# Filler matmuls on the Tensor engine in the attention bodies that are not "filling" ones and in the late expert quads

A Trainium2 kernel in raw Bass, reviewed for correctness before it was run.

## The reference

~~~python
import numpy as np
import jax
import jax.numpy as jnp
def _softmax(x, axis=-1):
    return jax.nn.softmax(x, axis=axis)
def _gelu(x):
    return jax.nn.gelu(x, approximate=True)
def _silu(x):
    return jax.nn.silu(x)
def _sigmoid(x):
    return jax.nn.sigmoid(x)
def _layernorm(x, axis=-1, eps=1e-05):
    m = jnp.mean(x, axis=axis, keepdims=True)
    v = jnp.var(x, axis=axis, keepdims=True)
    return (x - m) / jnp.sqrt(v + eps)
def _scatter_add(tgt, idx, src, axis=0):
    return tgt.at[idx].add(src)
def _segment_sum(src, seg, n):
    return jax.ops.segment_sum(src, seg, n)
kernel_name = 'mk_xattn_ffn_d1_seqx_r8_1ece05'
def setup_inputs(seed: int=0):
    np.random.seed(seed)
    _w = jnp.asarray
    def _rec_inputs():
        import jax
        import jax.numpy as jnp
        _rk = jax.random.key(seed)
        x = 7.22e-05 + 1 * jax.random.normal(jax.random.fold_in(_rk, 1), (16, 256, 128), jnp.float32)
        _lenS = 256 - jax.random.randint(jax.random.fold_in(_rk, 7), (16,), 0, max(1, 256 // 4) + 1, jnp.int32)
        _lenS2 = 64 - jax.random.randint(jax.random.fold_in(_rk, 8), (16,), 0, max(1, 64 // 4) + 1, jnp.int32)
        _ctx_768P = jax.random.normal(jax.random.fold_in(_rk, 11), (16, 16, 96), jnp.float32)
        _ctx_768c = jax.random.dirichlet(jax.random.fold_in(_rk, 511), 0.3 * jnp.ones((16,), jnp.float32), (16, 64))
        _ctx_768t = jnp.einsum('bsk,bkd->bsd', _ctx_768c, _ctx_768P)
        _ctx_768t = _ctx_768t * jax.lax.rsqrt(jnp.mean(jnp.square(_ctx_768t)) + 1e-12) * 0.953939
        ctx_768 = -0.000191848 + 0.999787 * (_ctx_768t + 0.3 * jax.random.normal(jax.random.fold_in(_rk, 611), (16, 64, 96), jnp.float32))
        return (x, ctx_768)
    x, ctx_768 = _rec_inputs()
    def _L0_xattn_setup():
        import math
        import jax, jax.numpy as jnp
        import numpy as np
        B, SQ, SKV = (4, 256, 256)
        D_EMBED, D_CROSS, D_ATT, N_HEADS = (128, 96, 128, 16)
        D_HEAD = D_ATT // N_HEADS
        def _split_heads(t):
            b, s, _ = t.shape
            return t.reshape(b, s, N_HEADS, D_HEAD).transpose(0, 2, 1, 3)
        key = jax.random.key(seed)
        ks = jax.random.split(key, 10)
        s_e = 1.0 / math.sqrt(D_EMBED)
        s_c = 1.0 / math.sqrt(D_CROSS)
        s_a = 1.0 / math.sqrt(D_ATT)
        return {'x': jax.random.normal(ks[0], (B, SQ, D_EMBED), jnp.float32), 'y': jax.random.normal(ks[1], (B, SKV, D_CROSS), jnp.float32), 'Wq': jax.random.normal(ks[2], (D_EMBED, D_ATT), jnp.float32) * s_e, 'bq': jax.random.normal(ks[3], (D_ATT,), jnp.float32) * 0.01, 'Wk': jax.random.normal(ks[4], (D_CROSS, D_ATT), jnp.float32) * s_c, 'bk': jax.random.normal(ks[5], (D_ATT,), jnp.float32) * 0.01, 'Wv': jax.random.normal(ks[6], (D_CROSS, D_ATT), jnp.float32) * s_c, 'bv': jax.random.normal(ks[7], (D_ATT,), jnp.float32) * 0.01, 'Wo': jax.random.normal(ks[8], (D_ATT, D_EMBED), jnp.float32) * s_a, 'bo': jax.random.normal(ks[9], (D_EMBED,), jnp.float32) * 0.01}
    _L0_xattn_all = _L0_xattn_setup()
    _L0_xattn_in = {k: v for k, v in _L0_xattn_all.items() if k in ('Wq', 'bq', 'Wk', 'bk', 'Wv', 'bv', 'Wo', 'bo')}
    del _L0_xattn_all
    def _L0_ffn_setup():
        import jax, jax.numpy as jnp
        import numpy as np
        from jax import lax
        HIDDEN = 128
        INTER = 64
        E = 64
        K = 6
        G = 8
        TG = 4
        NSH = 2
        ISH = INTER * NSH
        def _moe_forward(hidden_states, gate_w, gate_bias, eg_w, eu_w, ed_w, sg_w, su_w, sd_w):
            B, S, H = hidden_states.shape
            x = hidden_states.reshape(-1, H)
            T = x.shape[0]
            shared = jax.nn.silu(x @ sg_w.T) * (x @ su_w.T) @ sd_w.T
            logits = x @ gate_w.T
            scores = jax.nn.sigmoid(logits) + gate_bias
            group_scores = scores.reshape(T, G, E // G).max(axis=-1)
            _, sel_groups = lax.top_k(group_scores, TG)
            group_mask = jnp.zeros((T, G), scores.dtype).at[jnp.arange(T)[:, None], sel_groups].set(1.0)
            mask = jnp.repeat(group_mask, E // G, axis=1)
            masked_scores = scores * mask
            topk_w, topk_i = lax.top_k(masked_scores, K)
            topk_w = topk_w / (topk_w.sum(axis=-1, keepdims=True) + 1e-08)
            comb = jnp.zeros((T, E), x.dtype).at[jnp.arange(T)[:, None], topk_i].add(topk_w)
            h = jax.nn.silu(jnp.einsum('th,eih->eti', x, eg_w)) * jnp.einsum('th,eih->eti', x, eu_w)
            routed = jnp.einsum('eti,ehi,te->th', h, ed_w, comb)
            return (shared + routed).reshape(B, S, H)
        key = jax.random.key(seed)
        ks = jax.random.split(key, 9)
        s = 0.02
        return {'hidden_states': jax.random.normal(ks[0], (1, 128, HIDDEN), jnp.float32), 'gate_w': jax.random.normal(ks[1], (E, HIDDEN), jnp.float32) * s, 'gate_bias': jnp.zeros((E,), jnp.float32), 'eg_w': jax.random.normal(ks[2], (E, INTER, HIDDEN), jnp.float32) * s, 'eu_w': jax.random.normal(ks[3], (E, INTER, HIDDEN), jnp.float32) * s, 'ed_w': jax.random.normal(ks[4], (E, HIDDEN, INTER), jnp.float32) * s, 'sg_w': jax.random.normal(ks[5], (ISH, HIDDEN), jnp.float32) * s, 'su_w': jax.random.normal(ks[6], (ISH, HIDDEN), jnp.float32) * s, 'sd_w': jax.random.normal(ks[7], (HIDDEN, ISH), jnp.float32) * s}
    _L0_ffn_all = _L0_ffn_setup()
    _L0_ffn_in = {k: v for k, v in _L0_ffn_all.items() if k in ('gate_w', 'gate_bias', 'eg_w', 'eu_w', 'ed_w', 'sg_w', 'su_w', 'sd_w')}
    del _L0_ffn_all
    return {'x': x, 'ctx_768': ctx_768, 'L0_xattn_Wq': _L0_xattn_in['Wq'], 'L0_xattn_bq': _L0_xattn_in['bq'], 'L0_xattn_Wk': _L0_xattn_in['Wk'], 'L0_xattn_bk': _L0_xattn_in['bk'], 'L0_xattn_Wv': _L0_xattn_in['Wv'], 'L0_xattn_bv': _L0_xattn_in['bv'], 'L0_xattn_Wo': _L0_xattn_in['Wo'], 'L0_xattn_bo': _L0_xattn_in['bo'], 'L0_ffn_gate_w': _L0_ffn_in['gate_w'], 'L0_ffn_gate_bias': _L0_ffn_in['gate_bias'], 'L0_ffn_eg_w': _L0_ffn_in['eg_w'], 'L0_ffn_eu_w': _L0_ffn_in['eu_w'], 'L0_ffn_ed_w': _L0_ffn_in['ed_w'], 'L0_ffn_sg_w': _L0_ffn_in['sg_w'], 'L0_ffn_su_w': _L0_ffn_in['su_w'], 'L0_ffn_sd_w': _L0_ffn_in['sd_w']}
def reference(x, ctx_768, L0_xattn_Wq, L0_xattn_bq, L0_xattn_Wk, L0_xattn_bk, L0_xattn_Wv, L0_xattn_bv, L0_xattn_Wo, L0_xattn_bo, L0_ffn_gate_w, L0_ffn_gate_bias, L0_ffn_eg_w, L0_ffn_eu_w, L0_ffn_ed_w, L0_ffn_sg_w, L0_ffn_su_w, L0_ffn_sd_w):
    import jax
    import jax.numpy as jnp
    def _L0_xattn_ref(x, y, Wq, bq, Wk, bk, Wv, bv, Wo, bo):
        import math
        import jax, jax.numpy as jnp
        import numpy as np
        B, SQ, SKV = (4, 256, 256)
        D_EMBED, D_CROSS, D_ATT, N_HEADS = (128, 96, 128, 16)
        D_HEAD = D_ATT // N_HEADS
        def _split_heads(t):
            b, s, _ = t.shape
            return t.reshape(b, s, N_HEADS, D_HEAD).transpose(0, 2, 1, 3)
        q = _split_heads(x @ Wq + bq)
        k = _split_heads(y @ Wk + bk)
        v = _split_heads(y @ Wv + bv)
        scale = 1.0 / math.sqrt(D_HEAD)
        scores = jnp.einsum('bhqd,bhkd->bhqk', q, k) * scale
        weights = jax.nn.softmax(scores, axis=-1)
        out = jnp.einsum('bhqk,bhkd->bhqd', weights, v)
        out = out.transpose(0, 2, 1, 3).reshape(x.shape[0], x.shape[1], D_ATT)
        return out @ Wo + bo
    def _L0_ffn_ref(hidden_states, gate_w, gate_bias, eg_w, eu_w, ed_w, sg_w, su_w, sd_w):
        import jax, jax.numpy as jnp
        import numpy as np
        from jax import lax
        HIDDEN = 128
        INTER = 64
        E = 64
        K = 6
        G = 8
        TG = 4
        NSH = 2
        ISH = INTER * NSH
        def _moe_forward(hidden_states, gate_w, gate_bias, eg_w, eu_w, ed_w, sg_w, su_w, sd_w):
            B, S, H = hidden_states.shape
            x = hidden_states.reshape(-1, H)
            T = x.shape[0]
            shared = jax.nn.silu(x @ sg_w.T) * (x @ su_w.T) @ sd_w.T
            logits = x @ gate_w.T
            scores = jax.nn.sigmoid(logits) + gate_bias
            group_scores = scores.reshape(T, G, E // G).max(axis=-1)
            _, sel_groups = lax.top_k(group_scores, TG)
            group_mask = jnp.zeros((T, G), scores.dtype).at[jnp.arange(T)[:, None], sel_groups].set(1.0)
            mask = jnp.repeat(group_mask, E // G, axis=1)
            masked_scores = scores * mask
            topk_w, topk_i = lax.top_k(masked_scores, K)
            topk_w = topk_w / (topk_w.sum(axis=-1, keepdims=True) + 1e-08)
            comb = jnp.zeros((T, E), x.dtype).at[jnp.arange(T)[:, None], topk_i].add(topk_w)
            h = jax.nn.silu(jnp.einsum('th,eih->eti', x, eg_w)) * jnp.einsum('th,eih->eti', x, eu_w)
            routed = jnp.einsum('eti,ehi,te->th', h, ed_w, comb)
            return (shared + routed).reshape(B, S, H)
        return _moe_forward(hidden_states, gate_w, gate_bias, eg_w, eu_w, ed_w, sg_w, su_w, sd_w)
    x = x + _L0_xattn_ref(_layernorm(x, axis=-1), ctx_768, L0_xattn_Wq, L0_xattn_bq, L0_xattn_Wk, L0_xattn_bk, L0_xattn_Wv, L0_xattn_bv, L0_xattn_Wo, L0_xattn_bo)
    x = x + _L0_ffn_ref(_layernorm(x, axis=-1), L0_ffn_gate_w, L0_ffn_gate_bias, L0_ffn_eg_w, L0_ffn_eu_w, L0_ffn_ed_w, L0_ffn_sg_w, L0_ffn_su_w, L0_ffn_sd_w)
    return x
_drawn_inputs = setup_inputs
def setup_inputs(seed=0):
    import zlib
    import numpy as np
    out = dict(_drawn_inputs(seed))
    spreads = {'L0_ffn_gate_bias': (0.0, 0.8)}
    factors = {'L0_xattn_bq': 8.0,
     'L0_xattn_bk': 8.0,
     'L0_xattn_bv': 6.351,
     'L0_xattn_bo': 5.77,
     'L0_ffn_gate_w': 8.0,
     'L0_ffn_eg_w': 8.0,
     'L0_ffn_eu_w': 8.0,
     'L0_ffn_ed_w': 8.0,
     'L0_ffn_sg_w': 8.0,
     'L0_ffn_su_w': 8.0,
     'L0_ffn_sd_w': 8.0}
    for name, (base, spread) in spreads.items():
        noise = np.random.default_rng([zlib.crc32(name.encode()), seed]).standard_normal(out[name].shape)
        drawn = base * np.exp(spread * noise) if base else spread * noise
        out[name] = jnp.asarray(drawn.astype(out[name].dtype))
    for name, factor in factors.items():
        out[name] = (out[name] * factor).astype(out[name].dtype)
    return out
~~~

## The kernel before

This version passed the check below.

Parts that the change does not touch are left out, as marked.

~~~python
from contextlib import ExitStack
import numpy as np
import concourse.bass as bass
from concourse import mybir
F32 = mybir.dt.float32
BF16 = mybir.dt.bfloat16
I32 = mybir.dt.int32
U32 = mybir.dt.uint32
ALU = mybir.AluOpType
ACT = mybir.ActivationFunctionType
AX = mybir.AxisListType
P = 128
B = 16
TPB = 2
TOK = TPB * P
KV = 64
D = 128
DC = 96
NH = 16
DH = D // NH
HP = NH // 2
VW = 32
RG = 4
HR = NH // RG
CHUNK = 2 * TOK
E = 64
INTER = 64
G = 8
TOPK = 6
QUAD = 4
SLOTS = 4
YS_SLOTS = 4
U = P // 2
MOST_OPENED = TOK // U
HALVES = P // U
PAGES = (E + B * TOK * TOPK // U) // HALVES
NQ = PAGES // QUAD
EXPERT = D
PC = D + 1
FILL = B * TOK * TOPK // P // B
FIRST_FILL = PAGES % FILL
FILLS = PAGES // FILL
FILLS_AHEAD = 1 + (E // HALVES - FIRST_FILL) // FILL + 1
FIRST_SUM = (E // HALVES + FILL) // QUAD + 4
STORE_BEHIND = SLOTS + 2
FIRST_STORE = FIRST_SUM + 2 * TPB + STORE_BEHIND
SHARED_EARLY = 8
SHARED_LATE = B - 2
SCALE = 1.0 / float(np.sqrt(DH))
EPS = 1e-5
BIG = 3.0e38
TAKEN = -1.0e38
ROUTE_STEPS = 18
PLACE_STEPS = 30
VBUFS = 3
X_PIECES = ((0, 1), (1, 2), (2, 4), (4, 8), (8, 12), (12, 16))
CTX_PIECES = ((0, 1), (1, 2), (2, 6), (6, 16))
UPFRONT = 5
MADE = 8
POWER_AFTER = {}
def build(nc, x, ctx_cols, wq, bq, wk, bk, wv, bv, wo, bo, gate_cols, gate_bias, expert_gu, expert_d, shared_gu, shared_d, out, pages, results):
    with ExitStack() as ctx:
        def sb(name, shape, dt=F32):
            return ctx.enter_context(nc.sbuf_tensor(name, shape, dt))
        def ps(name, cols):
            return ctx.enter_context(nc.psum_tensor(name, [P, cols], F32))
        def sem(name):
            return ctx.enter_context(nc.semaphore(name))
        bank_s = ps("bank_s", RG * CHUNK)
        bank_q = ps("bank_q", 512)
        bank_o = ps("bank_o", 512)
        bank_r = ps("bank_r", 512)
        bank_w = ps("bank_w", 512)
        chunk = [bank_s[:, c * CHUNK:(c + 1) * CHUNK] for c in range(RG)]
        xt_ps = [bank_s[:, i * 512:(i + 1) * 512] for i in range(2)]
        gu_ps = [bank_s[:, i * 512:(i + 1) * 512] for i in range(2, 4)]
        w_gu = sb("w_gu", [P, E, 2 * INTER])
        w_d = sb("w_d", [HALVES * INTER, E, D])
        sgu_t = sb("sgu_t", [D, 2 * P])
        sg_t, su_t = sgu_t[:, 0:P], sgu_t[:, P:2 * P]
        sd_t = sb("sd_t", [P, D])
        x_all = sb("x_all", [P, B * TOK])
        xb = sb("xb", [P, B * TPB, D])
        ident = sb("ident", [P, P])
        before = sb("before", [P, P])
        before_h = sb("before_h", [P, P], BF16)
        ones_h = sb("ones_h", [P, P], BF16)
        head_mask = sb("head_mask", [P, NH])
        mask_r = sb("mask_r", [P, HR])
        below = sb("below", [P, HR])
        half_mask = sb("half_mask", [P, 2])
        iota_e = sb("iota_e", [P, E])
        zeros = sb("zeros", [P, E])
        wq_s = sb("wq_s", [D, D])
        wk_s = sb("wk_s", [DC, D])
        wv_s = sb("wv_s", [DC, D])
        wo_s = sb("wo_s", [D, D])
        bq_s = sb("bq_s", [D, 1])
        bqs_s = sb("bqs_s", [D, 1])
        bk_s = sb("bk_s", [D, 1])
        bv_s = sb("bv_s", [D, 1])
        bv_rep = sb("bv_rep", [D, P])
        bo_s = sb("bo_s", [P, D])
        bias_s = sb("bias_s", [P, TPB, D])
        gw_t = sb("gw_t", [D, E])
        gb_s = sb("gb_s", [P, E])
        gb_half = sb("gb_half", [P, E])
        bkm_s = sb("bkm_s", [P, HR])
        minus_half = sb("minus_half", [P, 2 * TPB])
        empty = sb("empty", [P, FILL, PC])
        st1 = sb("st1", [P, TPB, 6])
        mv = sb("mv", [P, 2 * TPB, 2])
        mv1, mv2 = mv[:, 0:TPB, :], mv[:, TPB:, :]
        ve = sb("ve", [P, 2 * TPB])
        nmr = [sb(f"nmr{i}", [P, 2 * TPB]) for i in range(2)]
        rstd = [sb(f"rstd{i}", [P, 2 * TPB]) for i in range(2)]
        st2 = sb("st2", [P, TPB, 6])
        xn = sb("xn", [P, TPB, D])
        xn_t = sb("xn_t", [P, TOK])
        q_t = [sb(f"q_t{i}", [P, TOK]) for i in range(2)]
        k_exp = [sb(f"k_exp{i}", [P, HR * KV]) for i in range(2)]
        v_s = [sb(f"v_s{i}", [P, HP, VW]) for i in range(VBUFS)]
        minus_max = sb("minus_max", [P, TPB, P])
        q_less = [sb(f"q_less{u}", [P, TOK]) for u in range(2)]
        p_t = sb("p_t", [P, RG, CHUNK])
        o_raw = sb("o_raw", [P, 2, TOK])
        rsum = sb("rsum", [P, TPB * NH])
        o_s = sb("o_s", [P, TPB * NH, DH])
        o_t = sb("o_t", [P, TOK])
        xn2 = [sb(f"xn2_{i}", [P, TPB, D]) for i in range(2)]
        sig = sb("sig", [P, TPB, E])
        score = sb("score", [P, TPB, E])
        grp = sb("grp", [P, TPB, G + 4])
        grp_top = sb("grp_top", [P, TPB, 8])
        grp_rep = sb("grp_rep", [P, TPB, G + 4])
        msk = sb("msk", [P, TPB, E + 2])
        msk_rep = sb("msk_rep", [P, TPB, E + 2])
        top = sb("top", [P, TPB, 8])
        top_at = sb("top_at", [P, TPB, 8], U32)
        wsum = sb("wsum", [P, TPB])
        weight = sb("weight", [P, B * TPB, TOPK])
        chosen = sb("chosen", [P, TPB, E], BF16)
        ranks = sb("ranks", [P, TPB + 1, E])
        fill = sb("fill", [P, E])
        base2 = sb("base2", [P, E])
        next_page = [sb(f"next_page{t}", [P, E]) for t in range(TPB)]
        rank = sb("rank", [P, TPB, E])
        filled_to = sb("filled_to", [P, E])
        full = sb("full", [P, E])
        opens = sb("opens", [P, E])
        first = sb("first", [P, E])
        jump = sb("jump", [P, E])
        jumped = sb("jumped", [P, TPB, E])
        row = sb("row", [P, TPB, E])
        move = sb("move", [P, E])
        picked = sb("picked", [P, TOPK, E])
        expert_f = sb("expert_f", [P, TPB, TOPK])
        place = sb("place", [P, TPB, TOPK])
        place_i = sb("place_i", [P, B * TPB, TOPK], I32)
        pg_all = sb("pg", [P, SLOTS * QUAD, PC])
        pg = [pg_all[:, j * QUAD:(j + 1) * QUAD, :] for j in range(SLOTS)]
        payload = [buf.rearrange("p (t k) c -> p t k c", t=TPB)
                   for buf in (sb("payload", [P, TPB * TOPK, PC])[:, :, :], pg_all[:, 0:TPB * TOPK, :])]
# ... lines 164 to 207 left out
        gu_lower, gu_upper, d_lower, d_upper = sem("gu_lower"), sem("gu_upper"), sem("d_lower"), sem("d_upper")
        sh_in, sh_silu, sh_ready, sh_done, sh_added = sem("sh_in"), sem("sh_silu"), sem("sh_ready"), sem("sh_done"), sem("sh_added")
        sh_bank, sh_out = (bank_r, bank_w), (bank_q, bank_o)
        ys_in = [sem(f"ys_in{j}") for j in range(YS_SLOTS)]
        added, summed, out_done = sem("added"), sem("summed"), sem("out_done")
# ... lines 213 to 229 left out
        FIRST_BODY, BODIES_END = -3, B + 3
# ... lines 231 to 485 left out
                    normalise_x(b + 3, side)
            body(FIRST_BODY)
            act.wait_ge(dve_made, 2)
            act.wait_ge(values_zeroed, VBUFS)
            body(FIRST_BODY + 1)
            for b in range(FIRST_BODY + 2, BODIES_END):
                body(b)
            def page_x(q):
                act.wait_ge(pxt_done, q + 1)
                copy(pxt[q % 2][:, :], xt_ps[q % 2]).then_inc(pxt_ready, 1)
            def page_result(q):
                j = q % SLOTS
                act.wait_ge(y_done, q + 1)
                if q >= SLOTS:
                    act.wait_ge(y_out[j], 16 * (q // SLOTS))
                copy(y_s[j][:, :, :], y_ps[q % 2][:, :].rearrange("p (g h) -> p g h", g=QUAD)).then_inc(y_ready, 1)
            upper_experts = {}
            def fetch_gu_upper(q):
                act.wait_ge(packed, q + 1)
                v = nc.values_load(expert_i[q % SLOTS][U:U + 1, 0:1], engines=(mybir.EngineType.Activation,), min_val=0,
                                   max_val=E ** QUAD - 1,
                                   skip_runtime_bounds_check_because="it packs four results of max_index over E experts")
                upper_experts[q] = [(v // E ** g) % E for g in range(QUAD)]
                if q >= 2:
                    act.wait_ge(gu_done, q - 1)
                for g, e in enumerate(upper_experts[q]):
                    copied = copy(gu_now[q % 2][:, g, 1, :], w_gu[:, bass.ds(e, 1), :].rearrange("p e i -> p (e i)"))
                copied.then_inc(gu_upper, 1)
            def fetch_d_upper(q):
                if q >= 3:
                    act.wait_ge(y_done, q - 2)
                for g, e in enumerate(upper_experts.pop(q)):
                    copied = copy(d_now[q % 3][INTER:2 * INTER, g, :],
                                  w_d[INTER:2 * INTER, bass.ds(e, 1), :].rearrange("p e h -> p (e h)"))
                copied.then_inc(d_upper, 1)
            def quad(q):
                act.wait_ge(gu_done, q + 1)
                if q > 0:
                    act.wait_ge(h_ready, HALVES * q)
                act.activation(s_act[:, :, :, :].rearrange("p g h t -> p (g h t)"), gu_ps[q % 2][0:INTER, :], ACT.Silu).then_inc(act_ready, 1)
                if q + 1 < NQ:
                    page_x(q + 1)
                if q == 0:
                    fetch_d_upper(0)
                    fetch_gu_upper(2)
                    fetch_d_upper(1)
                else:
                    page_result(q - 1)
                    if q == 1:
                        fetch_d_upper(2)
                    if q + 2 < NQ:
                        fetch_gu_upper(q + 2)
                        fetch_d_upper(q + 2)
            def shared(b):
                act.wait_ge(sh_in, b + 1)
                if b >= 2:
                    act.wait_ge(sh_ready, b - 1)
                act.activation(sh_act[b % 2][:, :], sh_bank[b % 2][:, 0:TOK], ACT.Silu).then_inc(sh_silu, 1)
            for b in range(SHARED_LATE):
                shared(b)
            act.wait_ge(experts_in, 48 * B)
            page_x(0)
            fetch_gu_upper(0)
            fetch_gu_upper(1)
            for b in range(SHARED_LATE, B):
                shared(b)
            for q in range(NQ):
                quad(q)
            page_result(NQ - 1)
        @block.vector
        def _(dve):
            dve.memset(empty[:, :, :], 0.0).then_inc(empty_ready, 1)
            dve.wait_ge(made, MADE)
            dve.memset(fill[:, :], 0.0)
            dve.memset(ones_h[:, :], 1.0)
            for g in range(QUAD):
                dve.memset(digit[:, g:g + 1], float(E ** g))
            for j in range(2):
                dve.memset(h_t[j][:, :, :, :], 0.0).then_inc(h_zeroed, 1)
            dve.memset(minus_max[:, :, :], 0.0)
            for r in range(RG):
                rows = slice(r * VW, (r + 1) * VW)
                dve.tensor_copy(below[rows, :].rearrange("p (u v) -> p u v", u=2),
                                ident[rows, r * VW:(r + 1) * VW].rearrange("p (u s) -> p u s", u=2)[:, :, 0:2])
            for u in range(2):
                dve.tensor_reduce(mask_r[:, 2 * u:2 * u + 2], head_mask[:, :].rearrange("p (r u v) -> p u v r", r=RG, u=2)[:, 1 - u, :, :],
                                  AX.X, ALU.add).then_inc(masks_made, 1)
            dve.wait_ge(masks_made, 2)
            for u in range(2):
                dve.tensor_tensor(half_mask[:, u:u + 1], mask_r[:, 2 - 2 * u:3 - 2 * u], mask_r[:, 3 - 2 * u:4 - 2 * u], ALU.add)
            dve.memset(next_page[1][:, :], float(E)).then_inc(dve_made, 1)
            def x_tile(i):
                return xb[:, bass.ds(i, 1), :].rearrange("p t h -> p (t h)")
            def stats(n, t, st, st_done):
                dve.bn_stats(st[:, t, :], x_tile(TPB * n + t)).then_inc(st_done, 1)
            def aggregate(st, mv, mv_done):
                for t in range(TPB):
                    dve.bn_aggr(mv[:, t, :], st[:, t, :]).then_inc(mv_done, 1)
            def maxima(b, j):
                dve.tensor_reduce(minus_max[:, j, :].rearrange("p (r u s) -> p r u s", r=RG, u=2)[:, :, :, 0:2],
                                  bank_s[:, :].rearrange("p (r t u v k) -> p r t u v k", r=RG, t=TPB, u=2, k=KV)[:, :, j, :, :, :], AX.X,
                                  ALU.max, negate=True).then_inc(mx_done, 1)
            def routing(n, fillers):
                at = {}
                def chained(name, ins):
                    at[name] = len(at) + 1
                    ins.then_inc(route, 1)
                def after(name):
                    dve.wait_ge(route, n * ROUTE_STEPS + at[name])
                def filler():
                    if fillers:
                        fillers.pop(0)()
                dve.wait_ge(sig_ready, n + 1)
                chained("score", dve.scalar_tensor_tensor(out=score[:, :, :], in0=sig[:, :, :], scalar=0.5,
                                                          in1=gb_half[:, :].unsqueeze(1).to_broadcast([P, TPB, E]),
                                                          op0=ALU.mult, op1=ALU.add))
                after("score")
                chained("groups", dve.tensor_reduce(grp[:, :, 0:G], score[:, :, :].rearrange("p t (g e) -> p t g e", g=G),
                                                    AX.X, ALU.max))
                after("groups")
                filler()
                for t in range(TPB):
                    chained(("top_groups", t), dve.max(grp_top[:, t, :], grp[:, t, :]))
                filler()
                after(("top_groups", 1))
                filler()
                for t in range(TPB):
                    chained(("kept", t), dve.match_replace(grp_rep[:, t, :], grp_top[:, t, :], grp[:, t, :], -BIG))
                for t in range(TPB):
                    after(("kept", t))
                    chained(("masked", t), dve.scalar_tensor_tensor(
                        out=msk[:, t, 0:E].rearrange("p (g e) -> p g e", g=G),
                        in0=grp_rep[:, t, 0:G].unsqueeze(2).to_broadcast([P, G, E // G]), scalar=TAKEN,
                        in1=score[:, t, :].rearrange("p (g e) -> p g e", g=G), op0=ALU.is_lt, op1=ALU.mult))
                filler()
                after(("masked", 1))
                filler()
                for t in range(TPB):
                    chained(("top", t), dve.max(top[:, t, :], msk[:, t, :]))
                after(("top", 1))
                chained("sum", dve.tensor_reduce(wsum[:, :], top[:, :, 8 - TOPK:8], AX.X, ALU.add))
                for t in range(TPB):
                    chained(("chosen", t), dve.match_replace(msk_rep[:, t, :], top[:, t, :], msk[:, t, :], -BIG))
                    chained(("index", t), dve.max_index(top_at[:, t, :], top[:, t, :], msk[:, t, :]))
                after("sum")
                chained("divisor", dve.tensor_scalar(wsum[:, :], wsum[:, :], 1e-8, None, ALU.add))
                after(("chosen", 1))
                dve.tensor_scalar(chosen[:, :, :], msk_rep[:, :, 0:E], TAKEN, None, ALU.is_lt).then_inc(chosen_ready, 1)
                after("divisor")
                chained("factor", dve.reciprocal(wsum[:, :], wsum[:, :]))
                after("factor")
# ... lines 637 to 861 left out
                copied.then_inc(d_lower, 1)
            def combine(n):
                dve.wait_ge(ys_in[n % YS_SLOTS], 16 * TOPK * (n // YS_SLOTS + 1))
                dve.wait_ge(sh_added, n // TPB + 1)
                xt = xb[:, n, :]
                for k in range(TOPK):
                    if k > 0:
                        dve.wait_ge(added, (TOPK - 1) * n + k)
                    part = dve.scalar_tensor_tensor(out=xt, in0=ys[n % YS_SLOTS][:, k, :], scalar=weight[:, n, k:k + 1], in1=xt,
                                                    op0=ALU.mult, op1=ALU.add)
                    part.then_inc(added if k < TOPK - 1 else summed, 1)
            def combine_next(q):
                n, odd = divmod(q - FIRST_SUM, 2)
                if n >= 0 and not odd:
                    combine(n)
            def quad(q):
                if 0 < q < NQ - 2:
                    pack_experts(q + 2)
                dve.wait_ge(act_ready, q + 1)
                if q >= 2:
                    dve.wait_ge(y_done, q - 1)
                for h in range(HALVES):
                    dve.tensor_tensor(h_t[q % 2][h * INTER:(h + 1) * INTER, :, h, :],
                                      gu_ps[q % 2][INTER:2 * INTER, :].rearrange("p (g h t) -> p g h t", g=QUAD, h=HALVES)[:, :, h, :],
                                      s_act[:, :, h, :], ALU.mult).then_inc(h_ready, 1)
                if q == 0:
                    fetch_d_lower(0)
                    pack_experts(2)
                    fetch_gu_lower(2)
                    fetch_d_lower(1)
                    for b in range(SHARED_LATE, B):
                        shared_sum(b)
                elif q + 2 < NQ:
                    if q == 1:
                        fetch_d_lower(2)
                    fetch_gu_lower(q + 2)
                    fetch_d_lower(q + 2)
                combine_next(q)
            def shared_product(b):
                dve.wait_ge(sh_silu, b + 1)
                if b >= 2:
                    dve.wait_ge(sh_done, b - 1)
                dve.tensor_tensor(sh_h[b % 2][:, :], sh_bank[b % 2][:, TOK:2 * TOK], sh_act[b % 2][:, :],
                                  ALU.mult).then_inc(sh_ready, 1)
            def shared_sum(b):
                dve.wait_ge(sh_done, b + 1)
                out_bank = (sh_out if b < SHARED_LATE else sh_bank)[b % 2]
                xt = xb[:, bass.ds(TPB * b, TPB), :]
                dve.tensor_tensor(xt, out_bank[:, 0:TOK].rearrange("p (t h) -> p t h", h=D), xt, ALU.add).then_inc(sh_added, 1)
            for b in range(SHARED_LATE):
                shared_product(b)
                if b > 0:
                    shared_sum(b - 1)
            shared_sum(SHARED_LATE - 1)
            dve.wait_ge(route, ROUTE_STEPS * B)
            dve.wait_ge(experts_in, 48 * B)
            pack_experts(0)
            fetch_gu_lower(0)
            pack_experts(1)
            fetch_gu_lower(1)
            for b in range(SHARED_LATE, B):
                shared_product(b)
            for q in range(NQ):
                quad(q)
            for n in range((NQ - FIRST_SUM + 1) // 2, TPB * B):
                combine(n)
        @block.tensor
        def _(pe):
            def transposes(outs, ins, done):
                for o, i in zip(outs, ins):
                    k = i.shape[0]
                    last = pe.transpose(o, i, ident[0:k, 0:k])
                last.then_inc(done, 1)
            def mm(dst, w, v):
                return pe.matmul(dst, w, v, start=True, stop=True)
            def transpose_x(n):
                pe.wait_ge(xn_ready, TPB * (n + 1))
                if n > 0:
                    pe.wait_ge(q_ready, n)
                    pe.wait_ge(kexp_ready, HR * n)
                    pe.wait_ge(vblk_ready, 2 * n)
                transposes([bank_q[:, t * P:(t + 1) * P] for t in range(TPB)], [xn[:, t, :] for t in range(TPB)], xt_done)
            def project(n):
                pe.wait_ge(xts_ready, n + 1)
                if n == 0:
                    pe.wait_ge(proj_in, 48)
                for i, (start, after) in enumerate(CTX_PIECES):
                    if n == start:
                        pe.wait_ge(ctx_in[i], 16)
                mm(bank_q[:, 0:TOK], wq_s[:, :], xn_t[:, :])
                mm(bank_q[:, TOK:TOK + KV], wk_s[:, :], ctx_t[:, n, 0:KV])
                mm(bank_q[:, TOK + KV:TOK + KV + D], ctx_t[:, n, :], wv_s[:, :]).then_inc(qkv_done, 1)
            def transpose_x2(n):
                side = n % 2
                pe.wait_ge(xn2_ready, TPB * (n + 1))
                pe.wait_ge(ranks_ready, n)
                transposes([bank_r[:, t * P:(t + 1) * P] for t in range(TPB)], [xn2[side][:, t, :] for t in range(TPB)], x2t_done)
            def logits(n):
                pe.wait_ge(x2t_ready, n + 1)
                if n == 0:
                    pe.wait_ge(gate_in, 32)
                for t in range(TPB):
                    last = mm(bank_r[:, TOK + t * E:TOK + (t + 1) * E], x_all[:, n * TOK + t * P:n * TOK + (t + 1) * P], gw_t[:, :])
                last.then_inc(logit_done, 1)
            def count_choosers(n):
                pe.wait_ge(chosen_ready, n + 1)
                mm(bank_r[:, 0:E], before_h[:, :], chosen[:, 0, :])
                pe.matmul(bank_r[:, E:2 * E], before_h[:, :], chosen[:, 1, :], start=True, stop=False)
                pe.matmul(bank_r[:, E:2 * E], ones_h[:, :], chosen[:, 0, :], start=False, stop=True)
                pe.matmul(bank_r[:, 2 * E:3 * E], ones_h[:, :], chosen[:, 0, :], start=True, stop=False)
                pe.matmul(bank_r[:, 2 * E:3 * E], ones_h[:, :], chosen[:, 1, :], start=False, stop=True).then_inc(ranks_done, 1)
            def scores(b):
                pe.wait_ge(q_ready, b + 1)
                pe.wait_ge(kexp_ready, HR * (b + 1))
                if b > 0:
                    pe.wait_ge(p_ready, RG * b)
                for j in range(TPB):
                    for r in range(RG):
                        rows = slice(r * VW, (r + 1) * VW)
                        last = mm(chunk[r][:, j * TOK:(j + 1) * TOK], q_t[b % 2][rows, j * P:(j + 1) * P], k_exp[b % 2][rows, :])
                last.then_inc(scores_done, 1)
            def transpose_max(b):
                pe.wait_ge(mx_done, TPB * (b + 1))
                transposes([bank_s[:, RG * CHUNK - TOK + t * P:RG * CHUNK - TOK + (t + 1) * P] for t in range(TPB)],
                           [minus_max[:, t, :] for t in range(TPB)], mxt_done)
            def products(b, c, u):
                rows = slice(c * VW, (c + 1) * VW)
                return mm(chunk[c][:, u * TOK:(u + 1) * TOK], k_exp[b % 2][rows, u * P:(u + 1) * P], q_less[u][rows, :])
            def shifted_scores(b):
                pe.wait_ge(less_ready, 2 * b + 1)
                for c in range(RG - 1):
                    products(b, c, 0)
                pe.wait_ge(less_ready, 2 * b + 2)
                products(b, RG - 1, 0)
                for c in range(RG):
                    products(b, c, 1).then_inc(chunk_done, 1)
            def values(b):
                pe.wait_ge(p_ready, RG * (b + 1))
                pe.wait_ge(vblk_ready, 2 * (b + 1))
                if b == 0:
                    pe.wait_ge(bias_ready, 1)
                else:
                    pe.wait_ge(x2_done, b)
                for a in range(HP):
                    j, half = a % RG, a // RG
                    last = mm(bank_o[j * VW:(j + 1) * VW, half * TOK:(half + 1) * TOK], v_s[b % VBUFS][:, a, :],
                              p_t[:, a // 2, (1 - a % 2) * TOK:(2 - a % 2) * TOK])
                last.then_inc(pv_done, 1)
            def transpose_back(b):
                pe.wait_ge(raw_ready, b + 1)
                transposes([bank_o[:, i * P:(i + 1) * P] for i in range(2 * TPB)],
                           [o_raw[:, i % 2, (i // 2) * P:(i // 2 + 1) * P] for i in range(2 * TPB)], back_done)
            def transpose_o(b):
                pe.wait_ge(o_ready, b + 1)
                o_flat = o_s[:, :, :].rearrange("p h d -> p (h d)")
                transposes([bank_o[:, t * P:(t + 1) * P] for t in range(TPB)],
                           [o_flat[:, t * P:(t + 1) * P] for t in range(TPB)], ot_done)
            def out_projection(b):
                pe.wait_ge(ot_ready, b + 1)
                pe.matmul(bank_o[:, TOK:TOK + TPB * D], ident[:, :], bias_s[:, :, :].rearrange("p t h -> p (t h)"),
                          start=True, stop=False)
                for t in range(TPB):
                    last = pe.matmul(bank_o[:, TOK + t * D:TOK + (t + 1) * D], o_t[:, t * P:(t + 1) * P], wo_s[:, :],
                                     start=False, stop=t == TPB - 1)
                last.then_inc(wo_done, 1)
            def filling_body(b):
                values(b - 1)
                if on(b - 3):
                    count_choosers(b - 3)
                transpose_x(b + 2)
                if on(b - 2):
                    transpose_x2(b - 2)
                    logits(b - 2)
                transpose_back(b - 1)
                transpose_max(b)
                transpose_o(b - 1)
                shifted_scores(b)
                out_projection(b - 1)
                project(b + 2)
                scores(b + 1)
            def body(b):
                if filling(b):
                    filling_body(b)
                    return
                if on(b - 1):
                    values(b - 1)
                if on(b + 2):
                    transpose_x(b + 2)
                if on(b - 3):
                    count_choosers(b - 3)
                if on(b - 1):
                    transpose_back(b - 1)
                if on(b):
                    transpose_max(b)
                if on(b - 2):
                    transpose_x2(b - 2)
                if on(b):
                    shifted_scores(b)
                if on(b - 2):
                    logits(b - 2)
                if on(b + 2):
                    project(b + 2)
                if on(b + 1):
                    scores(b + 1)
                if on(b - 1):
                    transpose_o(b - 1)
                    out_projection(b - 1)
            pe.wait_ge(ident_made, 1)
            body(FIRST_BODY)
            body(FIRST_BODY + 1)
            pe.wait_ge(bvrep_ready, 1)
            for t in range(TPB):
                last = mm(bank_o[:, t * D:(t + 1) * D], bv_rep[:, :], wo_s[:, :])
            last.then_inc(bias_done, 1)
            pe.wait_ge(dve_made, 2)
            for b in range(FIRST_BODY + 2, BODIES_END):
                body(b)
            def page_x(q):
                j = q % SLOTS
                pe.wait_ge(page_in[j], 16 * (q // SLOTS + 1))
                transposes([xt_ps[q % 2][:, g * P:(g + 1) * P] for g in range(QUAD)], [pg[j][:, g, 0:D] for g in range(QUAD)],
                           pxt_done)
            def gate_up(q):
                pe.wait_ge(pxt_ready, q + 1)
                pe.wait_ge(gu_lower, q + 1)
                pe.wait_ge(gu_upper, q + 1)
                for u in range(HALVES * QUAD):
                    g, h = divmod(u, HALVES)
                    last = mm(gu_ps[q % 2][:, u * U:(u + 1) * U], gu_now[q % 2][:, g, h, :], pxt[q % 2][:, u * U:(u + 1) * U])
                last.then_inc(gu_done, 1)
            def down(q):
                pe.wait_ge(h_ready, HALVES * (q + 1))
                pe.wait_ge(d_lower, q + 1)
                pe.wait_ge(d_upper, q + 1)
                if q >= 2:
                    pe.wait_ge(y_ready, q - 1)
                for g in range(QUAD):
                    last = mm(y_ps[q % 2][:, g * D:(g + 1) * D], h_t[q % 2][:, g, :, :].rearrange("p h t -> p (h t)"), d_now[q % 3][:, g, :])
                last.then_inc(y_done, 1)
            def shared_gate_up(b):
                cols = slice(b * TOK, (b + 1) * TOK)
                if b >= 2:
                    pe.wait_ge(sh_ready, b - 1)
                mm(sh_bank[b % 2][:, 0:TOK], sg_t[:, :], x_all[:, cols])
                mm(sh_bank[b % 2][:, TOK:2 * TOK], su_t[:, :], x_all[:, cols]).then_inc(sh_in, 1)
            def shared_down(b):
                pe.wait_ge(sh_ready, b + 1)
                if 2 <= b < SHARED_LATE:
                    pe.wait_ge(sh_added, b - 1)
                out_bank = (sh_out if b < SHARED_LATE else sh_bank)[b % 2]
                for t in range(TPB):
                    end = mm(out_bank[:, t * D:(t + 1) * D], sh_h[b % 2][:, t * P:(t + 1) * P], sd_t[:, :])
                end.then_inc(sh_done, 1)
            pe.wait_ge(p_ready, RG * B)
            pe.wait_ge(x2_done, B)
            pe.wait_ge(ranks_ready, B)
            pe.wait_ge(shared_in, 32)
            pe.wait_ge(vblk_ready, 2 * B)
            shared_gate_up(0)
            for b in range(1, SHARED_LATE):
                if b == SHARED_EARLY:
                    pe.wait_ge(scattered[1][0], 16 * TOPK * B // 2)
                shared_gate_up(b)
                shared_down(b - 1)
            shared_down(SHARED_LATE - 1)
            page_x(0)
            for b in range(SHARED_LATE, B):
                shared_gate_up(b)
            pe.wait_ge(sh_added, SHARED_LATE)
            pe.wait_ge(h_zeroed, 2)
            for q in range(NQ):
                gate_up(q)
                if q + 1 < NQ:
                    page_x(q + 1)
                if q > 0:
                    down(q - 1)
                if q == 0:
                    for b in range(SHARED_LATE, B):
                        shared_down(b)
            down(NQ - 1)
INPUTS = ["x", "ctx_768", "L0_xattn_Wq", "L0_xattn_bq", "L0_xattn_Wk", "L0_xattn_bk", "L0_xattn_Wv", "L0_xattn_bv",
          "L0_xattn_Wo", "L0_xattn_bo", "L0_ffn_gate_w", "L0_ffn_gate_bias", "L0_ffn_eg_w", "L0_ffn_eu_w",
          "L0_ffn_ed_w", "L0_ffn_sg_w", "L0_ffn_su_w", "L0_ffn_sd_w"]
def kernel(**inputs):
    import concourse.bacc as bacc
    from concourse.bass_utils import run_bass_kernel_spmd
    nc = bacc.Bacc("TRN2", target_bir_lowering=False, num_devices=1)
    w = {name.replace("L0_xattn_", "").replace("L0_ffn_", ""): np.asarray(inputs[name]) for name in INPUTS}
    ctx_cols = w["ctx_768"].transpose(2, 0, 1)
    layouts = {
        "x": w["x"], "ctx_cols": np.concatenate([ctx_cols, ctx_cols], axis=2),
        "wq": w["Wq"], "bq": w["bq"], "wk": w["Wk"], "bk": w["bk"], "wv": w["Wv"], "bv": w["bv"], "wo": w["Wo"], "bo": w["bo"],
        "gate_cols": w["gate_w"].T, "gate_bias": w["gate_bias"],
        "expert_gu": np.concatenate([w["eg_w"], w["eu_w"]], axis=1).transpose(2, 0, 1),
        "expert_d": w["ed_w"].transpose(2, 0, 1),
        "shared_gu": np.concatenate([w["sg_w"], w["su_w"]], axis=0).T, "shared_d": w["sd_w"].T}
    arrays, args = {}, []
    for name, a in layouts.items():
        a = np.ascontiguousarray(a)
        arrays[f"in_{name}"] = a
        args.append(nc.dram_tensor(f"in_{name}", a.shape, mybir.dt.from_np(a.dtype), kind="ExternalInput").ap())
    args.append(nc.dram_tensor("out_x", (B, TOK, D), F32, kind="ExternalOutput").ap())
    args.append(nc.dram_tensor("pages", (PAGES * P, PC), F32, kind="Internal").ap())
    args.append(nc.dram_tensor("results", (PAGES * P, D), F32, kind="Internal").ap())
    build(nc, *args)
    return run_bass_kernel_spmd(nc, [arrays], core_ids=[0]).results[0]["out_x"]
~~~

## The change

The Tensor engine's clock drops when the array sits idle, so the change fills expected gaps with throwaway matmuls to keep it at full rate. `keep_busy` multiplies two constant bf16 tiles, `ones_h` and a new `warm_in`, into `bank_w`, whose contents nobody needs at those times. The calls go into the attention bodies that are not "filling" ones and into the expert quads from `FIRST_SUM` on. Before the first call in the quads, a wait on `sh_added` ensures that the shared expert has finished with `bank_w`.

~~~diff
--- before.py
+++ after.py
@@ -84,8 +84,9 @@
         ident = sb("ident", [P, P])
         before = sb("before", [P, P])
         before_h = sb("before_h", [P, P], BF16)
         ones_h = sb("ones_h", [P, P], BF16)
+        warm_in = sb("warm_in", [P, 4 * P], BF16)
         head_mask = sb("head_mask", [P, NH])
         mask_r = sb("mask_r", [P, HR])
         below = sb("below", [P, HR])
         half_mask = sb("half_mask", [P, 2])
@@ -557,8 +558,9 @@
             dve.memset(empty[:, :, :], 0.0).then_inc(empty_ready, 1)
             dve.wait_ge(made, MADE)
             dve.memset(fill[:, :], 0.0)
             dve.memset(ones_h[:, :], 1.0)
+            dve.memset(warm_in[:, :], 1.0)
             for g in range(QUAD):
                 dve.memset(digit[:, g:g + 1], float(E ** g))
             for j in range(2):
                 dve.memset(h_t[j][:, :, :, :], 0.0).then_inc(h_zeroed, 1)
@@ -933,8 +935,11 @@
                     last = pe.transpose(o, i, ident[0:k, 0:k])
                 last.then_inc(done, 1)
             def mm(dst, w, v):
                 return pe.matmul(dst, w, v, start=True, stop=True)
+            def keep_busy(times):
+                for _ in range(times):
+                    mm(bank_w[:, :], ones_h[:, :], warm_in[:, :])
             def transpose_x(n):
                 pe.wait_ge(xn_ready, TPB * (n + 1))
                 if n > 0:
                     pe.wait_ge(q_ready, n)
@@ -1042,18 +1047,22 @@
             def body(b):
                 if filling(b):
                     filling_body(b)
                     return
+                keep_busy(5)
                 if on(b - 1):
                     values(b - 1)
                 if on(b + 2):
                     transpose_x(b + 2)
                 if on(b - 3):
                     count_choosers(b - 3)
+                keep_busy(3)
                 if on(b - 1):
                     transpose_back(b - 1)
+                keep_busy(2)
                 if on(b):
                     transpose_max(b)
+                keep_busy(4)
                 if on(b - 2):
                     transpose_x2(b - 2)
                 if on(b):
                     shifted_scores(b)
@@ -1062,10 +1071,12 @@
                 if on(b + 2):
                     project(b + 2)
                 if on(b + 1):
                     scores(b + 1)
+                keep_busy(2)
                 if on(b - 1):
                     transpose_o(b - 1)
+                    keep_busy(2)
                     out_projection(b - 1)
             pe.wait_ge(ident_made, 1)
             body(FIRST_BODY)
             body(FIRST_BODY + 1)
@@ -1129,8 +1140,12 @@
                 shared_gate_up(b)
             pe.wait_ge(sh_added, SHARED_LATE)
             pe.wait_ge(h_zeroed, 2)
             for q in range(NQ):
+                if q == FIRST_SUM:
+                    pe.wait_ge(sh_added, B)
+                if q >= FIRST_SUM:
+                    keep_busy(4)
                 gate_up(q)
                 if q + 1 < NQ:
                     page_x(q + 1)
                 if q > 0:
~~~

## The check

The check is the build for the chip, then a run in the instruction-level simulator with its race detector on. The run must end, and the outputs must be finite and agree with the reference within bounds. The ways it can end:

A. it passes
B. a data race: two accesses to the same memory (SBUF, PSUM or DRAM) that nothing orders, a PSUM bank conflict among them
C. a semaphore race: a wait that different increments can meet, or an increment or clear that is not ordered with a wait and can change what the wait sees
D. deadlock or hang: instructions wait on each other for ever, whether the build finds the cycle, the simulator stops, or the run times out
E. NaN or inf turns up in an output or on the way
F. wrong values: finite, but they differ from the reference by more than the check allows
G. a read of memory that was never written or still holds another tile's data, or an access out of bounds
H. the build refuses the kernel: no space, an operand or instruction that the hardware rules do not allow, or a check of the builder such as low-precision accumulation
I. the chip stops the program with an error

## The review, before the run

**Operands of the filler matmuls (least trusted).** `keep_busy` reads `ones_h` and `warm_in`. Both are written by the Vector engine, in `dve.memset(ones_h[:, :], 1.0)` and `dve.memset(warm_in[:, :], 1.0)`. These come after `memset(empty)` (12 × 129 = 1548 elements per partition) and after `dve.wait_ge(made, MADE)`.

Neither memset carries an increment of its own. A semaphore that covers both and that the Tensor engine waits on is `dve_made`, incremented at the end of the setup by `dve.memset(next_page[1][:, :], float(E)).then_inc(dve_made, 1)`.

The Tensor stream starts with `pe.wait_ge(ident_made, 1)`, `body(FIRST_BODY)`, `body(FIRST_BODY + 1)`. Only after those, and after the bias matmuls, comes `pe.wait_ge(dve_made, 2)`.

`body(-3)` cannot take the filling branch, because `filling_body` would call `values(-4)` unguarded. In the old version all its `on(...)` guards were false, so it issued nothing. Now it issues 5 + 3 + 2 + 4 + 2 = 16 matmuls behind `ident_made` alone. `body(-2)` adds 5 more before `transpose_x(0)` reaches its wait on `xn_ready`.

`ident_made` cannot cover the memsets. No Vector instruction shown increments it, and the Vector engine itself waits for `made` before it reads `ident`. The only earlier Vector signal shown is `empty_ready`, which fires before both memsets.

The old first reader of `ones_h`, `count_choosers(0)`, runs in body 3, behind `dve_made` and `chosen_ready`. The filler has no such cover. The engines share SBUF and only a semaphore orders them, so the two memsets are unordered against at least 21 matmuls that read the same bytes.

In time the matmuls probably come first. They then read unwritten SBUF, which is NaN in the simulator. Nothing reads their result in `bank_w`, since `shared_gate_up(1)` overwrites it with `start=True`. The outputs would therefore not show the fault. The race detector should report the memset against the matmul read. A check on NaN or on unwritten reads could speak earlier.

**`bank_w` in the attention phase.** The Tensor code shown uses `bank_s`, `bank_q`, `bank_o` and `bank_r` there. `bank_w` is first used by `shared_gate_up(1)` on the same engine, later in program order. Safe.

**`bank_w` in the quads.** `shared_down(15)` writes it in trip 0, and the Vector engine's `shared_sum(15)` reads it and increments `sh_added`. FIRST_SUM = (32 + 12) // 4 + 4 = 15. `pe.wait_ge(sh_added, B)` there needs all 16 increments, the last two of which come in the Vector engine's `quad(0)`. No cycle, and the ScalarE reads of that bank precede `sh_added` through `sh_silu`, `sh_ready` and `sh_done`.

`y_ps` is defined out of sight. `down(0)` was never ordered after the late sums in banks r and w, so in a version that passed the buffer it writes must be `bank_q` or `bank_o`, and the second buffer is likely the other of the two. So likely no overlap with the filler.

**Shapes and flags.** bf16 [128,128] against bf16 [128,512] gives 512 fp32 columns, exactly one PSUM bank, the limit the Trainium skill's PSUM page gives. `start=True, stop=True` clears written-bits in `bank_w` only. No accumulation group is open there.

**Semaphores.** No increment is added. The one new wait is on a counter with a single producer, so existing counts stand.

**Space.** `warm_in` adds 1 KiB per partition. The tensors shown come to roughly 161 KiB, and the hidden ones (context, expert staging, results) bring the total near the limit of about 208 KiB. A small risk of refusal remains.

**Numerics.** The filler does not feed any result.

Chances: A 5%, B 55%, C 1%, D 1%, E 15%, F 1%, G 16%, H 5%, I 1%.

Forecast: B.

## The result

The version read memory that it had not written, or went out of bounds.

~~~text
RuntimeError: Attempt to read data for sbuf tensor ones_h (id: 15) accessed memory that's uninitialized
~~~

## The repair

A later version passed the same check. Against the failing version:

~~~diff
--- before.py
+++ after.py
@@ -1042,43 +1042,44 @@
                 transpose_o(b - 1)
                 shifted_scores(b)
                 out_projection(b - 1)
                 project(b + 2)
                 scores(b + 1)
             def body(b):
                 if filling(b):
                     filling_body(b)
                     return
-                keep_busy(5)
+                fill = keep_busy if b >= FIRST_BODY + 2 else lambda times: None
+                fill(5)
                 if on(b - 1):
                     values(b - 1)
                 if on(b + 2):
                     transpose_x(b + 2)
                 if on(b - 3):
                     count_choosers(b - 3)
-                keep_busy(3)
+                fill(3)
                 if on(b - 1):
                     transpose_back(b - 1)
-                keep_busy(2)
+                fill(2)
                 if on(b):
                     transpose_max(b)
-                keep_busy(4)
+                fill(4)
                 if on(b - 2):
                     transpose_x2(b - 2)
                 if on(b):
                     shifted_scores(b)
                 if on(b - 2):
                     logits(b - 2)
                 if on(b + 2):
                     project(b + 2)
                 if on(b + 1):
                     scores(b + 1)
-                keep_busy(2)
+                fill(2)
                 if on(b - 1):
                     transpose_o(b - 1)
                     keep_busy(2)
                     out_projection(b - 1)
             pe.wait_ge(ident_made, 1)
             body(FIRST_BODY)
             body(FIRST_BODY + 1)
             pe.wait_ge(bvrep_ready, 1)
             for t in range(TPB):
~~~

## Which parts matter

Each of these was run through the same check:

- only the part of the repair at lines 1051 to 1051 (from `keep_busy(5)`) of the failing version: read memory that it had not written, or went out of bounds, as before
- the repair without its part at lines 1058 to 1064 (from `keep_busy(3)`) of the failing version: read memory that it had not written, or went out of bounds, as before
- the repair without its part at lines 1075 to 1075 (from `keep_busy(2)`) of the failing version: read memory that it had not written, or went out of bounds, as before

## Why

**The fault.** `keep_busy` reads `ones_h` as its stationary operand in `mm(bank_w[:, :], ones_h[:, :], warm_in[:, :])`. `ones_h` gets its contents from the Vector engine's `dve.memset(ones_h[:, :], 1.0)`, which carries no increment. The Tensor stream begins:

`pe.wait_ge(ident_made, 1)`, `body(FIRST_BODY)`, `body(FIRST_BODY + 1)`

Only later does it reach `pe.wait_ge(dve_made, 2)`. The bodies at b = -3 and b = -2 are therefore issued before the wait that follows the Vector engine's setup.

**Order of events.** The body at b = -3 cannot be a filling one, since `filling_body` would call `values(-4)` unguarded. Its guarded calls fall away, but the new calls outside any guard issue 5 + 3 + 2 + 4 + 2 = 16 matmuls behind `ident_made` alone.

Meanwhile the Vector engine must first finish `dve.memset(empty[:, :, :], 0.0)`. That is 12 × 129 = 1548 elements per partition, about 1.6 µs at the one element per cycle that the Trainium skill's page "VectorE: DVE Perf Modes" gives. It must then pass `dve.wait_ge(made, MADE)` with MADE = 8, and clear `fill`, before it reaches `ones_h`. The matmul came first, and the simulator stopped at its read:

`Attempt to read data for sbuf tensor ones_h (id: 15) accessed memory that's uninitialized`

**The repair.** `fill = keep_busy if b >= FIRST_BODY + 2 else lambda times: None` makes the filler do nothing for b = -3 and b = -2. The first body with filler is b = -1, which stands after `pe.wait_ge(dve_made, 2)`. The shown increment of that semaphore is on `dve.memset(next_page[1][:, :], float(E))`, behind both memsets in the Vector stream. This removes the early reads, so it is a cure and not a silencing. The local name `fill` hides the SBUF tensor `fill` only inside `body`.

**Which parts are needed.**
- Guarding `keep_busy(5)` alone still fails, because the calls with 3, 2, 4 and 2 still run early.
- Leaving out the part from `keep_busy(3)` (the calls with 3, 2 and 4) still fails.
- Leaving out only the part at the unguarded `keep_busy(2)` after `scores(b + 1)` still fails. Its two matmuls in the body at b = -3 are then the first work after `ident_made`, so two are enough.

No run leaves out the first part alone. It defines `fill`, so it cannot be dropped by itself. No run separates the three calls of the middle part.

**What has nothing to do with it.** The `keep_busy(2)` under `if on(b - 1)` stays as it was and the later version passes; that guard drops it in both early bodies. The filler in the quads, `pe.wait_ge(sh_added, B)` and the space for `warm_in` are also unchanged in the version that passes.

**Not settled.** The message names only `ones_h`. That `warm_in` was unwritten too follows from its memset coming next, but no run shows it. Who increments `ident_made`, who gives the second increment of `dve_made`, and how `on` and `filling` are defined, is in lines left out. Whether the race detector would also have reported the pair is not shown, as the run stopped at the read. Another repair would issue the two memsets first, give them a semaphore, and have the Tensor engine wait on it before `body(FIRST_BODY)`, which keeps the early filler (not run).

## On a chip

By the lines shown, probably no wrong output: the early matmuls would multiply whatever bytes SBUF held and put the product in `bank_w`, which `shared_gate_up(1)` later overwrites with `start=True`, and the Trainium skill's page "PSUM — Partial Sum Buffer" says such a first matmul overwrites. This rests on the code shown and that page. Uses of `bank_w` in the lines left out, and a run on a chip, are not shown.

## The review in hindsight

The review named the cause in full: the unguarded filler in the bodies at -3 and -2, `ident_made` as the only cover, and the memset of `ones_h` with no increment the Tensor engine had waited for. It chose B at 55% and gave G 16%.

The step that went wrong is the last one: "In time the matmuls probably come first", followed in the same paragraph by "The race detector should report the memset against the matmul read. A check on NaN or on unwritten reads could speak earlier." The first sentence already speaks for E or G rather than B. If the read comes first, it meets unwritten bytes at once, and the run shows that the simulator refuses such a read and stops there. The review noted that an unwritten-read check could be earlier but did not follow its own order of events.

Part of the evidence for that was at hand. The review itself counted 1548 elements of `empty` and the wait for `made` ahead of `ones_h`. The Tensor engine's first filler waited for one increment of `ident_made`, though when that comes is in lines left out.

The points it judged safe, on `bank_w` in the quads, `y_ps` and the new wait, are not contradicted, and the small risk it left open on space did not come true: the later version passes with all of them unchanged.

## What to carry to other kernels

When filler or warm-up work is put into a shared loop body, check the first trips too, where guarded calls may all fall away and the body may have issued nothing before. For each constant the filler reads, find its writer and the wait that covers it, and see whether that wait stands before the first trip or after it. If it stands after, each filler call that runs before it needs a guard or an earlier wait: here one remaining call site of two matmuls was enough to fail. A read that is not ordered after its only writer is a fault whichever comes first in time. To forecast the report, estimate the order: if the read comes first, expect this simulator to report an unwritten read.
